# A change to a kernel

A Trainium2 kernel in raw Bass. Each change is traced through the code before it is run; then its result is given, and at the end why.

## The inputs

From the reference program:

~~~python
kernel_name = 'mk_adaln_d1_jaxref_r4_3fa73c'
~~~

The reference program's inputs, by name, type and shape:

~~~text
L0_attn_h_t: float32 [4, 1024, 256]
L0_attn_W_DQ: float32 [256, 32]
L0_attn_b_DQ: float32 [32]
L0_attn_W_UQ: float32 [32, 1024]
L0_attn_b_UQ: float32 [1024]
L0_attn_W_DKV: float32 [256, 32]
L0_attn_b_DKV: float32 [32]
L0_attn_W_UK: float32 [32, 1024]
L0_attn_b_UK: float32 [1024]
L0_attn_W_UV: float32 [32, 1024]
L0_attn_b_UV: float32 [1024]
L0_attn_W_QR: float32 [32, 256]
L0_attn_b_QR: float32 [256]
L0_attn_W_KR: float32 [256, 32]
L0_attn_b_KR: float32 [32]
L0_attn_W_O: float32 [1024, 256]
L0_attn_b_O: float32 [256]
L0_ffn_router_w: float32 [8, 256]
L0_ffn_w1: float32 [8, 256, 1024]
L0_ffn_b1: float32 [8, 1024]
L0_ffn_w2: float32 [8, 1024, 256]
L0_ffn_b2: float32 [8, 256]
L0_c: float32 [4, 256]
L0_wmod: float32 [256, 1536]
~~~

## The kernel

This version passes the check below. Parts that the changes do not touch are left out, as marked.

~~~python
from contextlib import ExitStack
import numpy as np
import concourse.bass as bass
from concourse import mybir
fp32 = mybir.dt.float32
fp16 = mybir.dt.float16
bf16 = mybir.dt.bfloat16
i32 = mybir.dt.int32
u32 = mybir.dt.uint32
ALU = mybir.AluOpType
ACT = mybir.ActivationFunctionType
AX = mybir.AxisListType
P = 128
B, S, D = 4, 1024, 256
H, DK, DC, DR = 8, 128, 32, 32
E, F = 8, 1024
N = B * S
CAP = -(-3 * N // (2 * E))
KD = D // P
ST = S // P
NT = N // P
SLOTS = E * CAP
ET = CAP // P
FT = F // P
HALF = 512
LR = DC + DR
QROWS = 3 * DC + 2
SCALE = float(DK + DR) ** -0.5
# ... lines 29 to 42 stand in the diff
    kept_gates = nc.dram_tensor("kept_gates", [B, 4 * D], fp32).ap()
    ctx = ExitStack()
    with ctx:
        def sem(name):
            return ctx.enter_context(nc.semaphore(name))
        def sb(scope, name, shape, dt=fp32):
            return scope.enter_context(nc.sbuf_tensor(name, shape, dt))
        def ps(scope, name, shape, dt=fp32):
            return scope.enter_context(nc.psum_tensor(name, shape, dt))
        ident = sb(ctx, "ident", [P, P])
        ident16 = sb(ctx, "ident16", [P, P], fp16)
        upto16 = sb(ctx, "upto16", [P, P], fp16)
        ones16 = sb(ctx, "ones16", [P, P], fp16)
        mod = sb(ctx, "mod", [P, B, 4, D])
        GA, SB_, CB, GB = range(4)
        proj = sb(ctx, "proj", [P, KD, D])
        attn_bias = sb(ctx, "attn_bias", [P, D])
        cols = sb(ctx, "cols", [P, 96])
        b1T = cols[:, 0:64].rearrange("p (e f) -> p e f", e=E)
        rwT = cols[:, 64:80].rearrange("p (e k) -> p k e", e=E)
        rev = sb(ctx, "rev", [P, E])
# ... lines 64 to 72 stand in the diff
            eng.wait_ge(const_v, 1)
            for sm, value in waits:
                eng.wait_ge(sm, value)
        inner = ExitStack()
        KA = sb(inner, "KA", [P, N], fp16)
        CQ = sb(inner, "CQ", [QROWS + 1, 2, N], fp16)
        KX = sb(inner, "KX", [QROWS + 1, KRING, S], fp16)
        VV = sb(inner, "VV", [P, NT, VP], fp16)
        V32 = sb(inner, "V32", [P, NT, DC + 1])
# ... lines 82 to 85 left out
        projb = latents.enter_context(nc.sbuf_tensor("projb", [P, B, KD, D], fp32, side="right"))
        one = ExitStack()
        GROUP = 4
        NG = NT // GROUP
        xs = x1
        wk = sb(one, "wk", [P, KD, P])
        wq = sb(one, "wq", [P, KD, 3 * DC])
        bk = sb(one, "bk", [P, 1])
        bq = sb(one, "bq", [3 * DC, 1])
        uq = sb(one, "uq", [QROWS, H * DK])
        qr = sb(one, "qr", [QROWS, H, DR])
        ukv = sb(one, "ukv", [2 * DC, H * DK])
        rows = sb(one, "rows", [96, P])
# ... lines 99 to 105 stand in the diff
        shift_row = sb(one, "shift_row", [B, 2 * D])
        gate_row = sb(one, "gate_row", [B, 4, D])
        shiftT = sb(one, "shiftT", [P, 4, B])
# ... lines 109 to 115 stand in the diff
        rstd = sb(one, "rstd", [P, NT])
        nmr = sb(one, "nmr", [P, NT])
        xn = sb(one, "xn", [P, 4, GROUP, D])
        hT = sb(one, "hT", [P, 2, KD, S])
        sign = sb(one, "sign", [B, 2, D])
        size = sb(one, "size", [B, 2, D])
        gbias = sb(one, "gbias", [P, D])
        t_ps = [ps(one, f"t_ps{n}", [P, HALF]) for n in range(3)]
# ... lines 124 to 132 left out
        const_p = sem("const_p")
# ... lines 134 to 158 left out
        SHIFT, COLUMNS, GATES, UQ, UKV, PROJ, BIAS, FOLD, SIDE = 0, 1, 2, 4, 6, 7, 9, 10, 12
        GATE_STEPS = 5
        with nc.Block() as block:
            @block.sync
            def _(sp):
# ... lines 164 to 186 left out
                    load_x(g)
                sp.wait_ge(gate_steps, GATE_STEPS)
                sp.dma_start(kept_gates, gate_row[:].rearrange("b m d -> b (m d)")).then_inc(gates_kept, 16)
# ... lines 190 to 200 stand in the diff
                    ac.dma_start(dst, src).then_inc(sm, 16)
                load(rows[80:88, :], c.rearrange("b (k p) -> (b k) p", p=P), rows_in)
                load(rows[88:96, :], b_UV.rearrange("(h d) -> h d", d=DK), rows_in)
# ... lines 204 to 255 left out
            def _(pool):
                nc.gpsimd.memset(ident[:], 0.0).then_inc(const_p, 1)
                nc.gpsimd.memset(ident16[:], 0.0).then_inc(const_p, 1)
                nc.gpsimd.memset(upto16[:], 1.0).then_inc(const_p, 1)
                pool.wait_ge(const_p, 3)
                for m in (ident, ident16):
                    nc.gpsimd.affine_select(out=m[:], in_=m[:], compare_op=ALU.not_equal, fill=1.0, base=0,
                                            pattern=[[-1, P]], channel_multiplier=1).then_inc(const_p, 1)
                nc.gpsimd.affine_select(out=upto16[:], in_=upto16[:], compare_op=ALU.is_ge, fill=0.0, base=0,
                                        pattern=[[1, P]], channel_multiplier=-1).then_inc(const_p, 1)
# ... lines 266 to 271 stand in the diff
                def power(g):
# ... lines 273 to 303 stand in the diff
                        nc.vector.bn_stats(stats[:, n, :], xs[:, n, :]).then_inc(ln_v, 1)
                    v.wait_ge(ln_v, g * (2 * GROUP) + GROUP)
                    for n in range(GROUP * g, GROUP * (g + 1)):
                        nc.vector.bn_aggr(mv[:, n, :], stats[:, n, :]).then_inc(ln_v, 1)
                    v.wait_ge(ln_v, (g + 1) * (2 * GROUP))
                    at = slice(g * GROUP, (g + 1) * GROUP)
                    nc.vector.tensor_scalar(vare[:, at], mv[:, at, 1], EPS, None, ALU.add).then_inc(ln_var, 1)
                def shift_of(g):
                    at = slice(g * GROUP, (g + 1) * GROUP)
                    v.wait_ge(ln_rstd, g + 1)
                    nc.vector.scalar_tensor_tensor(nmr[:, at], mv[:, at, 0], -1.0, rstd[:, at], ALU.mult, ALU.mult).then_inc(ln_shift, 1)
                def side_out(n):
                    v.wait_ge(side_ready, n + 1)
                    bank = t_ps[2]
                    if n == SHIFT:
                        nc.vector.tensor_copy(shift_row[:], bank[0:B, :]).then_inc(side_done, 1)
                    elif n == COLUMNS:
                        nc.vector.tensor_copy(shiftT[:, 0:2, :], bank[:, 0:2 * B].rearrange("p (m b) -> p m b", b=B)).then_inc(shift_done, 1)
# ... lines 322 to 354 left out
                def keys_low(b):
                    at = slice(b * S, (b + 1) * S)
# ... lines 357 to 359 left out
                def queries_low(b):
                    at = slice(b * S, (b + 1) * S)
# ... lines 362 to 364 left out
                def take_values(b):
                    v.wait_ge(v_ready, b + 1)
                    tiles = slice(b * ST, (b + 1) * ST)
# ... lines 368 to 406 left out
                nc.vector.tensor_copy(bvrep[:], cols[:, 88:96].unsqueeze(2).broadcast_to([P, H, P])).then_inc(cols_done, 1)
# ... lines 408 to 412 left out
                take_values(0)
                spread(6)
                v.wait_ge(const_p, 9)
# ... lines 416 to 421 stand in the diff
                side_out(PROJ)
                side_out(PROJ + 1)
                shift_of(7)
# ... lines 425 to 440 left out
            def _(te):
                mm = nc.tensor.matmul
                def turn(g):
                    te.wait_ge(ln_xn, GROUP * g + GROUP)
                    for k in range(KD):
# ... lines 446 to 449 left out
                        for t in range(GROUP):
                            last = nc.tensor.transpose(t_ps[k][:, t * P:(t + 1) * P],
                                                       xn[:, g % 4, t, k * P:(k + 1) * P], ident[:])
                        last.then_inc(xT_ready, 1)
                def latent(b, which):
# ... lines 455 to 459 left out
                    for g in range(2):
                        if which == 0:
                            te.wait_ge(hT_ready, 4 * b + 2 * g + 2)
                        for k in range(KD):
                            last = mm(o[0:m, g * HALF:(g + 1) * HALF], w[:, k, :], hT[:, b % 2, k, g * HALF:(g + 1) * HALF],
                                      start=k == 0, stop=k == KD - 1)
                    last.then_inc(kq_ready, 1)
                def values(b):
# ... lines 468 to 470 left out
                    for t in range(ST):
                        last = nc.tensor.transpose(v_ps[:, t, :], KA[:, b * S + t * P:b * S + (t + 1) * P], ident16[:])
                    last.then_inc(v_ready, 1)
                def side(n):
# ... lines 475 to 483 left out
                    if n == COLUMNS:
                        for m in range(4):
                            last = nc.tensor.transpose(bank[:, m * B:(m + 1) * B], shift_row[:, m * P:(m + 1) * P], ident[0:B, 0:B])
                    elif n < UQ:
                        c = 0 if n == SHIFT else n - GATES + 1
                        for k in range(KD):
                            last = mm(bank[0:B, :], silc[:, :, k], wm[:, k, c * HALF:(c + 1) * HALF], start=k == 0, stop=k == KD - 1)
                    elif n < UKV:
                        for h in range(4):
                            last = nc.tensor.transpose(bank[:, h * P:h * P + QROWS], uq[:, (4 * (n - UQ) + h) * DK:(4 * (n - UQ) + h + 1) * DK],
                                                       ident[0:QROWS, 0:QROWS])
                    elif n == UKV:
                        for h in range(H):
                            last = nc.tensor.transpose(bank[:, h * 2 * DC:(h + 1) * 2 * DC], ukv[:, h * DK:(h + 1) * DK],
                                                       ident[0:2 * DC, 0:2 * DC])
                    elif n >= FOLD:
                        for i in range(4):
                            h = 4 * (n - FOLD) + i
                            at = slice(i * P, i * P + QROWS)
                            for r in (0, LR):
                                mm(bank[r:r + DC, at], ukvT[:, h, 0:DC], uqT[:, h, 0:QROWS], start=True, stop=True)
                                last = mm(bank[r + DC:r + LR, at], qr[:, h, :], ident[0:QROWS, 0:QROWS], start=True, stop=True)
# ... lines 506 to 553 left out
        o_n = latents.enter_context(nc.sbuf_tensor("o_n", [P, NT, D], fp32, side="right"))
# ... lines 555 to 599 left out
        with nc.Block() as block:
# ... lines 601 to 718 left out
            def _(v):
# ... lines 720 to 730 left out
                def keys_low(n, f):
                    v.wait_ge(kh_done, 2 * n + f + 1)
                    at = KX[LR:QROWS - 1, n % KRING, f * HALF:(f + 1) * HALF]
# ... lines 734 to 753 left out
        four = ExitStack()
# ... lines 755 to 759 left out
        w2l = sb(four, "w2l", [P, 2, FT, D], fp16)
# ... lines 761 to 764 left out
        w1_high = sem("w1_high")
        w2_high = sem("w2_high")
        w1_low = sem("w1_low")
# ... lines 768 to 777 stand in the diff
        mv3 = sb(three, "mv3", [P, NT, 2])
        var3 = sb(three, "var3", [P, NT])
        rstd3 = sb(three, "rstd3", [P, NT])
        top = sb(three, "top", [P, ST])
        below = sb(three, "below", [P, ST, E])
        ex = sb(three, "ex", [P, ST, E])
        ranked = sb(three, "ranked", [P, ST, E])
        best = sb(three, "best", [P, ST])
        onehot = sb(three, "onehot", [P, ST, E], fp16)
        seen = sb(three, "seen", [P, E])
        earlier = sb(three, "earlier", [P, E], fp16)
        picked = sb(three, "picked", [P, ST, E])
        pos = sb(three, "pos", [P, ST])
        start_of = sb(three, "start_of", [P, ST])
        kept = sb(three, "kept", [P, ST])
# ... lines 793 to 803 stand in the diff
        x1_done = sem("x1_done")
        stat3 = sem("stat3")
        mean3 = sem("mean3")
# ... lines 807 to 809 left out
        divided = sem("divided")
        modulated = sem("modulated")
        turned = sem("turned")
        turned_out = sem("turned_out")
        logits = sem("logits")
# ... lines 815 to 848 stand in the diff
                sp.dma_start(w2f[:], w2_e[1]).then_inc(w2_in, 16)
            @block.scalar
            def _(ac):
                def stage_heads(n):
                    ac.wait_ge(o_turned, n + 1)
                    if n >= 2:
                        ac.wait_ge(projected, n - 1)
                    nc.scalar.activation(stage[:, n % 2, :, :], oT_ps[n % 2][:], ACT.Copy).then_inc(staged, 1)
# ... lines 857 to 863 stand in the diff
                        ac.wait_ge(logits, n - 1)
                    nc.scalar.activation(hsT[:, n % 2, :, :], tr_ps[n % 2][:], ACT.Copy).then_inc(turned_out, 1)
                def exponentials(b):
                    ac.wait_ge(route, b * NROUTE + R_BELOW)
                    if b:
                        ac.wait_ge(route, (b - 1) * NROUTE + R_TOTAL)
                    nc.scalar.activation(ex[:], below[:], ACT.Exp).then_inc(exps3, 1)
                def weight(n):
                    b = n // ST
                    ac.wait_ge(route, b * NROUTE + R_GATE)
                    if b >= 2:
                        ac.wait_ge(gates_out[b % 2], 16)
                    nc.scalar.activation(gb_row[:, b % 2, n % ST, :], mod[:, b, GB, :], ACT.Copy,
                                         scale=gate_of[:, n:n + 1]).then_inc(weighted, 1)
                stage_heads(0)
                for g, j, n in rounds():
                    if n + 1 < NT:
                        stage_heads(n + 1)
                    if 0 <= n - TURN_LAG - 1 < NT:
                        take_turned(n - TURN_LAG - 1)
                    if 0 <= n - SCALE_LAG < NT:
# ... lines 885 to 893 stand in the diff
                ac.wait_ge(w2_in, 16)
                nc.scalar.activation(w2h[:, 0], w2f[:], ACT.Copy).then_inc(w2_high, 1)
            @block.gpsimd
            def _(pool):
                def power(g):
                    at = slice(g * GROUP, (g + 1) * GROUP)
                    pool.wait_ge(var3_done, g + 1)
# ... lines 901 to 929 stand in the diff
                def residual(n):
                    v.wait_ge(projected, n + 1)
                    V.tensor_tensor(x1[:, n, :], a_ps[n % 2][:, 0:D], x1[:, n, :], ALU.add).then_inc(x1_done, 1)
                def spread(n):
                    v.wait_ge(x1_done, n + 1)
                    V.bn_stats(st3[:, n, :], x1[:, n, :]).then_inc(stat3, 1)
                def moments(n):
                    v.wait_ge(stat3, n + 1)
                    V.bn_aggr(mv3[:, n, :], st3[:, n, :]).then_inc(mean3, 1)
                def variances(g):
                    at = slice(g * GROUP, (g + 1) * GROUP)
                    v.wait_ge(mean3, (g + 1) * GROUP)
# ... lines 942 to 948 stand in the diff
                rev_w = rev[:].unsqueeze(1).broadcast_to([P, ST, E])
                first_w = first_slot[:].unsqueeze(1).broadcast_to([P, ST, E])
                def choose(b):
                    lg_ps = lp_ps[b % 2][:, 0, :, :]
                    at = b * NROUTE
                    v.wait_ge(logits, (b + 1) * ST)
                    V.tensor_reduce(top[:], lg_ps, AX.X, ALU.max).then_inc(route, 1)
                    if b:
                        v.wait_ge(exps3, b)
                    v.wait_ge(route, at + 1)
                    V.tensor_tensor(below[:], lg_ps, wide(top[:]), ALU.subtract).then_inc(route, 1)
                    v.wait_ge(route, at + 2)
                    V.scalar_tensor_tensor(ranked[:], below[:], 0.0, rev_w, ALU.is_equal, ALU.mult).then_inc(route, 1)
                    v.wait_ge(route, at + 3)
                    V.tensor_reduce(best[:], ranked[:], AX.X, ALU.max).then_inc(route, 1)
# ... lines 964 to 971 left out
                def place(b):
                    at = b * NROUTE + 7
                    tiles = slice(b * ST, (b + 1) * ST)
                    v.wait_ge(pos_ready, b + 1)
                    V.tensor_tensor(picked[:], lp_ps[b % 2][:, 1, :, :], onehot[:], ALU.mult).then_inc(route, 1)
                    V.tensor_reduce(seen[:], onehot[:].rearrange("p t e -> p e t"), AX.X, ALU.add).then_inc(route, 1)
                    v.wait_ge(route, at + 1)
                    V.tensor_reduce(pos[:], picked[:], AX.X, ALU.add).then_inc(route, 1)
                    v.wait_ge(route, at + 2)
                    if b:
                        V.tensor_tensor(earlier[:], earlier[:], seen[:], ALU.add).then_inc(route, 1)
                    else:
                        V.tensor_copy(earlier[:], seen[:]).then_inc(route, 1)
                    v.wait_ge(route, at + 3)
                    V.tensor_scalar(kept[:], pos[:], float(CAP), None, ALU.is_le).then_inc(route, 1)
                    V.tensor_tensor(slot_f[:], pos[:], start_of[:], ALU.add).then_inc(route, 1)
                    v.wait_ge(exps3, b + 1)
                    V.tensor_reduce(total[:], ex[:], AX.X, ALU.add).then_inc(route, 1)
                    v.wait_ge(route, at + 6)
                    V.scalar_tensor_tensor(moved[:], slot_f[:], trash[:], kept[:], ALU.subtract, ALU.mult).then_inc(route, 1)
# ... lines 992 to 998 stand in the diff
                    if 0 < n <= NT:
                        moments(n - 1)
# ... lines 1001 to 1003 left out
                    if n < NT:
                        spread(n)
                    if j == 1 and routed_at(g) is not None:
# ... lines 1007 to 1012 stand in the diff
                V.tensor_tensor(w2l[:, 0], w2f[:], w2h[:, 0], ALU.subtract).then_inc(w2_low, 1)
            @block.tensor
            def _(te):
                mm = nc.tensor.matmul
                def turn_heads(n):
                    if n >= 2:
                        te.wait_ge(staged, n - 1)
                    for k in range(KD):
                        last = nc.tensor.transpose(oT_ps[n % 2][:, k, :], o_n[:, n, k * P:(k + 1) * P], ident[:])
                    last.then_inc(o_turned, 1)
                def project(n):
# ... lines 1024 to 1026 left out
                    for a in range(KD):
                        last = mm(a_ps[n % 2][:, 0:D], stage[:, n % 2, a, :], projb[:, n // ST, a, :], start=a == 0, stop=a == KD - 1)
                    last.then_inc(projected, 1)
                def turn(n):
                    te.wait_ge(modulated, n + 1)
# ... lines 1032 to 1044 stand in the diff
                def positions(b):
                    te.wait_ge(route, b * NROUTE + R_ONEHOT)
                    pos_ps = lp_ps[b % 2][:, 1, :, :]
                    flat = pos_ps.rearrange("p t e -> p (t e)")
                    mm(flat, upto16[:], onehot[:].rearrange("p t e -> p (t e)"), start=True, stop=False)
                    if b:
                        mm(pos_ps, ones16[:], earlier[:].unsqueeze(1).broadcast_to([P, ST, E]), start=False, stop=False)
                    for t in range(ST - 1):
# ... lines 1053 to 1058 stand in the diff
                    if n + 2 < NT:
                        turn_heads(n + 2)
                    if n < NT:
                        project(n)
                    if 0 <= n - TURN_LAG - 2 < NT:
                        route_logits(n - TURN_LAG - 2)
                    if 0 <= n - TURN_LAG < NT:
# ... lines 1066 to 1076 stand in the diff
        act_h = sb(four, "act_h", [P, FT, CAP], fp16)
        act_l = sb(four, "act_l", [P, FT, CAP], fp16)
        tb = sb(four, "tb", [P, ET, 2 * D])
        yo = sb(four, "yo", [P, ET, D])
        NW = CAP // 2
        TURNS = KD * ET // 4
        xt_ps = [ps(four, f"xt_ps{n}", [P, HALF]) for n in range(2)]
# ... lines 1084 to 1090 stand in the diff
        up_ready = sem("up_ready")
        gelu_done = sem("gelu_done")
        act_high = sem("act_high")
        act_low = sem("act_low")
        y_ready = sem("y_ready")
        y_based = sem("y_based")
        y_gated = sem("y_gated")
        y_whole = sem("y_whole")
# ... lines 1099 to 1138 stand in the diff
                    nc.gpsimd.indirect_dma_start(
                        out=tb[:, s, :], out_offset=None, in_=tbuf,
                        in_offset=bass.IndirectOffsetOnAxis(ap=who(e, s), axis=0),
                        bounds_check=N - 1, oob_is_err=False).then_inc(gathered, 16)
                def send(e, s):
                    pool.wait_ge(y_whole, ET * e + s + 1)
                    nc.gpsimd.indirect_dma_start(
                        out=out_rows, out_offset=bass.IndirectOffsetOnAxis(ap=who(e, s), axis=0),
                        in_=yo[:, s, :], in_offset=None,
                        bounds_check=N - 1, oob_is_err=False).then_inc(returned[s], 16)
                nc.gpsimd.memset(tb[:], 0.0).then_inc(tb_clear, 1)
                pool.wait_ge(tb_clear, 1)
                pool.wait_ge(tokens_out, 16 * 2 * B)
# ... lines 1152 to 1160 stand in the diff
            def _(ac):
                def rows_high(e, r):
                    ac.wait_ge(xt_ready, TURNS * e + r + 1)
                    nc.scalar.activation(xh[:, e % 2, r * HALF:(r + 1) * HALF], xt_ps[(TURNS * e + r) % 2][:],
                                         ACT.Copy).then_inc(xh_done, 1)
# ... lines 1166 to 1173 left out
                def high(e, f):
                    i = FT * e + f
                    if e:
                        ac.wait_ge(y_ready, ET * e)
                    ac.wait_ge(gelu_done, i + 1)
                    nc.scalar.activation(act_h[:, f, :], act_f[:, i % 3, :], ACT.Copy).then_inc(act_high, 1)
                def up_weights_high(e):
                    ac.wait_ge(w1_in, 16 * (e + 1))
                    nc.scalar.activation(w1h[:, e % 2], w1f[:], ACT.Copy).then_inc(w1_high, 1)
                def down_weights_high(e):
                    ac.wait_ge(w2_in, 16 * (e + 1))
                    nc.scalar.activation(w2h[:, e % 2], w2f[:], ACT.Copy).then_inc(w2_high, 1)
                for r in range(TURNS):
                    rows_high(0, r)
                for e in range(E):
                    gelu(e, 0)
                    for f in range(1, FT):
                        gelu(e, f)
                        high(e, f - 1)
                        if e == 0 and f == 4:
                            up_weights_high(1)
                    high(e, FT - 1)
                    if e + 1 < E:
                        for r in range(TURNS):
# ... lines 1198 to 1202 left out
            def _(v):
                V = nc.vector
                def rows_low(e, r):
                    at = slice(r * HALF, (r + 1) * HALF)
                    v.wait_ge(xh_done, TURNS * e + r + 1)
# ... lines 1208 to 1219 left out
                def base(e, s):
# ... lines 1221 to 1226 left out
                    V.tensor_tensor(yo[:, s, :], y_ps[s % 2][:, 0:D], b2w[:, e % 2, :], ALU.add).then_inc(y_based, 1)
                def gate(e, s):
                    i = ET * e + s
                    if s == 0:
                        v.wait_ge(gathered, 16 * ET * (e + 1))
                    v.wait_ge(y_based, i + 1)
                    V.tensor_tensor(yo[:, s, :], yo[:, s, :], tb[:, s, D:2 * D], ALU.mult).then_inc(y_gated, 1)
                def whole(e, s):
                    i = ET * e + s
                    v.wait_ge(y_gated, i + 1)
                    V.tensor_tensor(yo[:, s, :], yo[:, s, :], tb[:, s, 0:D], ALU.add).then_inc(y_whole, 1)
                for r in range(TURNS):
                    rows_low(0, r)
                for e in range(E):
                    for f in range(FT):
                        low(e, f)
                        if f == (1 if e else 4) and e + 1 < E:
                            up_weights_low(e + 1)
                    if e + 1 < E:
                        rows_low(e + 1, 0)
                        rows_low(e + 1, 1)
                    for s in range(ET):
                        base(e, s)
# ... lines 1250 to 1254 left out
                        whole(e, s)
            @block.tensor
            def _(te):
# ... lines 1258 to 1270 stand in the diff
                    if f == 0:
                        te.wait_ge(xl_done, TURNS * (e + 1))
                        te.wait_ge(w1_low, e + 1)
                    if i >= 2:
                        te.wait_ge(gelu_done, i - 1)
                    for w, x, c in ((w1h, xh, 0), (w1h, xl, 1), (w1l, xh, 2)):
                        for k in range(KD):
                            for n in range(2):
                                last = mm(g_ps4[i % 2][:, n, 0:NW], w[:, u, k, f * P:(f + 1) * P],
                                          x[:, u, k * CAP + n * NW:k * CAP + (n + 1) * NW],
                                          start=c == 0 and k == 0, stop=c == 2 and k == KD - 1)
                    last.then_inc(up_ready, 1)
                def down(e, s):
# ... lines 1284 to 1288 left out
                    for f in range(FT):
                        if s == 0:
                            te.wait_ge(act_low, FT * e + f + 1)
                        for x, w, c in ((act_h, w2h, 0), (act_h, w2l, 1), (act_l, w2h, 2)):
                            last = mm(y_ps[s % 2][:, 0:D], x[:, f, s * P:(s + 1) * P], w[:, u, f, :],
# ... lines 1294 to 1325 left out
~~~

## The check

Each version is built for the chip and then run in the instruction-level simulator with its race detector on. The run must end, and the outputs must be finite and agree with the reference within bounds. A version can fail by a data race, a semaphore race, a deadlock, NaN or inf, wrong values, a read of memory that it has not written, or a refusal by the build. The simulator fills memory that was never written with NaN and refuses most reads of bytes that still belong to an earlier tile.

## Change 1, to the kernel above

~~~diff
--- before.py
+++ after.py
@@ -29,14 +29,14 @@
 EPS = 1e-5
 VC = 2 * DC + 1
 VP = 2 * DC + 2
-ROW = D + 4
-NOBODY = 1 << 20
+BLOCKS = E * ET
 KRING = 4
 def adaln_block(nc, h_t, W_DQ, b_DQ, W_UQ, b_UQ, W_DKV, b_DKV, W_UK, b_UK, W_UV, b_UV, W_QR, b_QR,
                 W_KR, b_KR, W_O, b_O, router_w, w1, b1, w2, b2, c, wmod, out):
     x_tiles = h_t.rearrange("b (t p) d -> p (b t) d", p=P)
     out_tiles = out.rearrange("b (t p) d -> p (b t) d", p=P)
-    xbuf = nc.dram_tensor("xbuf", [SLOTS + P, ROW], fp32).ap()
+    token_rows = nc.dram_tensor("token_rows", [N, D], fp32).ap()
+    token_tiles = token_rows.rearrange("(t p) d -> p t d", p=P)
     tbuf = nc.dram_tensor("tbuf", [N, 2 * D], fp32).ap()
     tbuf_tiles = tbuf.rearrange("(t p) d -> p t d", p=P)
     out_rows = out.rearrange("b s d -> (b s) d")
@@ -64,9 +64,11 @@
         first_slot = sb(ctx, "first_slot", [P, E])
         trash = sb(ctx, "trash", [P, 1])
         minus_half = sb(ctx, "minus_half", [P, ST])
+        lane_of = sb(ctx, "lane_of", [P, P])
+        block_of = sb(ctx, "block_of", [P, BLOCKS])
+        token_parts = sb(ctx, "token_parts", [P, 2, NT], i32)
         x1 = sb(ctx, "x1", [P, NT, D])
         gate_of = sb(ctx, "gate_of", [P, NT])
-        zeroed = sem("zeroed")
         const_v = sem("const_v")
         def wait_apart(eng, *waits):
             waits = [(sm, value if isinstance(value, int) else eng.compute_val(value)) for sm, value in waits]
@@ -99,7 +101,7 @@
         wo = sb(one, "wo", [DK, H, D])
         bo = sb(one, "bo", [1, D])
         wm = sb(one, "wm", [P, KD, 6 * D])
-        iota_i = sb(one, "iota_i", [P, 2 * E + 1], i32)
+        iota_i = sb(one, "iota_i", [P, 2 * E + 1 + P + BLOCKS], i32)
         silc = sb(one, "silc", [P, B, KD])
         bvrep = sb(one, "bvrep", [P, H, P])
         onesrow = sb(one, "onesrow", [1, P])
@@ -109,7 +111,6 @@
         uqT = sb(one, "uqT", [P, H, P])
         ukvT = sb(one, "ukvT", [P, H, 2 * DC])
         G = sb(one, "G", [P, H, QROWS])
-        zeros = sb(one, "zeros", [P, 7, ROW])
         stats = sb(one, "stats", [P, NT, 6])
         mv = sb(one, "mv", [P, NT, 2])
         vare = sb(one, "vare", [P, NT])
@@ -190,11 +191,6 @@
                 sp.wait_ge(gates_kept, 16)
                 sp.dma_start(mod[:].rearrange("p b m d -> p (b m d)"),
                              kept_gates.rearrange("(a b) n -> a (b n)", a=1).broadcast_to([P, B * 4 * D])).then_inc(mod_in, 16)
-                sp.wait_ge(const_v, 3)
-                for n in range((SLOTS + P) // (7 * P)):
-                    sp.dma_start(xbuf[n * 7 * P:(n + 1) * 7 * P, :].rearrange("(p r) d -> p (r d)", p=P),
-                                 zeros[:].rearrange("p r d -> p (r d)")).then_inc(zeroed, 16)
-                sp.wait_ge(zeroed, 16 * ((SLOTS + P) // (7 * P)))
             @block.scalar
             def _(ac):
                 def load(dst, src, sm):
@@ -266,6 +262,11 @@
                 nc.gpsimd.iota(iota_i[:, 0:E], pattern=[[-1, E]], base=E, channel_multiplier=0).then_inc(const_p, 1)
                 nc.gpsimd.iota(iota_i[:, E:2 * E], pattern=[[CAP, E]], base=-1, channel_multiplier=0).then_inc(const_p, 1)
                 nc.gpsimd.iota(iota_i[:, 2 * E:2 * E + 1], pattern=[[0, 1]], base=SLOTS, channel_multiplier=1).then_inc(const_p, 1)
+                nc.gpsimd.iota(iota_i[:, 2 * E + 1:2 * E + 1 + P], pattern=[[1, P]], base=0, channel_multiplier=0).then_inc(const_p, 1)
+                nc.gpsimd.iota(iota_i[:, 2 * E + 1 + P:2 * E + 1 + P + BLOCKS], pattern=[[1, BLOCKS]], base=0,
+                               channel_multiplier=0).then_inc(const_p, 1)
+                nc.gpsimd.iota(token_parts[:, 0, :], pattern=[[P, NT]], base=-N, channel_multiplier=0).then_inc(const_p, 1)
+                nc.gpsimd.iota(token_parts[:, 1, :], pattern=[[0, NT]], base=0, channel_multiplier=1).then_inc(const_p, 1)
                 def fill(n, dst, value):
                     pool.wait_ge(const_p, n)
                     nc.gpsimd.memset(dst, value).then_inc(const_p, 1)
@@ -273,31 +274,28 @@
                     at = slice(g * GROUP, (g + 1) * GROUP)
                     pool.wait_ge(ln_var, g + 1)
                     nc.gpsimd.tensor_tensor(rstd[:, at], vare[:, at], minus_half[:, 0:GROUP], ALU.pow).then_inc(ln_rstd, 1)
-                fill(9, ones16[:], 1.0)
-                fill(10, onesrow[:], 1.0)
-                fill(11, VV[:, :, 2 * DC:VP], 1.0)
-                pool.wait_ge(const_p, 12)
+                fill(13, ones16[:], 1.0)
+                fill(14, onesrow[:], 1.0)
+                fill(15, VV[:, :, 2 * DC:VP], 1.0)
+                pool.wait_ge(const_p, 16)
                 pool.wait_ge(const_v, 1)
                 power(0)
                 pool.wait_ge(ln_rstd, 1)
-                fill(12, KX[3 * DC:QROWS + 1, :, :], -1.0)
-                pool.wait_ge(const_p, 13)
+                fill(16, KX[3 * DC:QROWS + 1, :, :], -1.0)
+                pool.wait_ge(const_p, 17)
                 power(1)
                 pool.wait_ge(ln_rstd, 2)
-                fill(13, CQ[3 * DC:QROWS, 0, :], 1.0)
-                pool.wait_ge(const_p, 14)
+                fill(17, CQ[3 * DC:QROWS, 0, :], 1.0)
+                pool.wait_ge(const_p, 18)
                 power(2)
                 pool.wait_ge(ln_rstd, 3)
-                fill(14, V32[:, :, DC:DC + 1], 1.0)
-                pool.wait_ge(const_p, 15)
+                fill(18, V32[:, :, DC:DC + 1], 1.0)
+                pool.wait_ge(const_p, 19)
                 for g in range(3, NG):
                     power(g)
             @block.vector
             def _(v):
                 nc.vector.memset(minus_half[:], -0.5).then_inc(const_v, 1)
-                nc.vector.memset(zeros[:], 0.0).then_inc(const_v, 1)
-                v.wait_ge(const_v, 2)
-                nc.vector.memset(zeros[:].bitcast(i32)[:, :, D:D + 1], NOBODY).then_inc(const_v, 1)
                 def spread(g):
                     v.wait_ge(x_in[g], 16)
                     for n in range(GROUP * g, GROUP * (g + 1)):
@@ -416,6 +414,8 @@
                 nc.vector.tensor_copy(rev[:], iota_i[:, 0:E])
                 nc.vector.tensor_copy(first_slot[:], iota_i[:, E:2 * E])
                 nc.vector.tensor_copy(trash[:], iota_i[:, 2 * E:2 * E + 1])
+                nc.vector.tensor_copy(lane_of[:], iota_i[:, 2 * E + 1:2 * E + 1 + P])
+                nc.vector.tensor_copy(block_of[:], iota_i[:, 2 * E + 1 + P:2 * E + 1 + P + BLOCKS])
                 shift_of(6)
                 keys_low(1)
                 spread(7)
@@ -768,10 +768,23 @@
         w2_low = sem("w2_low")
         tokens_out = sem("tokens_out")
         gates_out = [sem(f"gates_out{n}") for n in range(2)]
-        scattered = sem("scattered")
+        rows_out = [sem(f"rows_out{b}") for b in range(B)]
+        collected = sem("collected")
+        xb_clear = sem("xb_clear")
+        xb_in = [sem(f"xb_in{n}") for n in range(ET)]
+        xb = sb(four, "xb", [P, ET, D])
+        slot_token = sb(four, "slot_token", [P, BLOCKS], u32)
+        def who(e, s):
+            return slot_token[:, e * ET + s:e * ET + s + 1]
+        def rows_of(e, s):
+            nc.gpsimd.indirect_dma_start(
+                out=xb[:, s, :], out_offset=None, in_=token_rows,
+                in_offset=bass.IndirectOffsetOnAxis(ap=who(e, s), axis=0),
+                bounds_check=N - 1, oob_is_err=False).then_inc(xb_in[s], 16)
+        HS = 3 * ST
         three = ExitStack()
         stage = sb(three, "stage", [P, 2, KD, P])
-        hs = sb(three, "hs", [P, NT, ROW])
+        hs = sb(three, "hs", [P, HS, D])
         gb_row = sb(three, "gb_row", [P, 2, ST, D])
         hsT = sb(three, "hsT", [P, 2, KD, P])
         st3 = sb(three, "st3", [P, NT, 6])
@@ -793,11 +806,17 @@
         slot_f = sb(three, "slot_f", [P, ST])
         moved = sb(three, "moved", [P, ST])
         total = sb(three, "total", [P, ST])
-        to_slot = sb(three, "to_slot", [P, NT], u32)
+        to_slot = sb(three, "to_slot", [P, ST], i32)
+        block_at = sb(three, "block_at", [P, ST], i32)
+        lane_at = sb(three, "lane_at", [P, ST])
+        block_hot = sb(three, "block_hot", [P, ST, BLOCKS], fp16)
+        token_hot = sb(three, "token_hot", [P, 2, ST, BLOCKS], fp16)
+        lane_hot = sb(three, "lane_hot", [P, ST, P], fp16)
         oT_ps = [ps(three, f"oT_ps{n}", [P, KD, P]) for n in range(2)]
         a_ps = [ps(three, f"a_ps{n}", [P, HALF]) for n in range(2)]
         tr_ps = [ps(three, f"tr_ps{n}", [P, KD, P]) for n in range(2)]
-        lp_ps = [ps(three, f"lp_ps{n}", [P, 2, ST, E]) for n in range(2)]
+        lp_ps = [ps(three, f"lp_ps{n}", [P, 3, ST, E]) for n in range(2)]
+        table_f = sb(three, "table_f", [P, 2, BLOCKS])
         o_turned = sem("o_turned")
         staged = sem("staged")
         projected = sem("projected")
@@ -815,34 +834,40 @@
         exps3 = sem("exps3")
         route = sem("route")
         pos_ready = sem("pos_ready")
-        numbered = sem("numbered")
+        tabled = sem("tabled")
         weighted = sem("weighted")
-        NROUTE = 17
-        R_BELOW, R_ONEHOT, R_TOTAL, R_GATE, R_SLOTS = 2, 5, 14, 16, 17
+        NROUTE = 22
+        R_BELOW, R_ONEHOT, R_TOTAL, R_GATE, R_TOKENS = 2, 5, 14, 16, 22
         GROUP = 4
         NG = NT // GROUP
-        SCALE_LAG, TURN_LAG, SCATTER_LAG = 6, 8, 20
+        SCALE_LAG, TURN_LAG, WEIGHT_LAG = 6, 8, 20
         def rounds():
             for g in range(NG + 3):
                 for j in range(GROUP):
                     yield g, j, GROUP * g + j
         def routed_at(g):
             return g // 2 - 2 if g % 2 == 0 and g >= 4 else None
+        def tabled_at(g):
+            return g // 2 - 2 if g % 2 == 1 and g >= 5 else None
         with nc.Block() as block:
             @block.sync
             def _(sp):
                 sp.dma_start(w1f[:], w1_e[0]).then_inc(w1_in, 16)
                 sp.dma_start(w2f[:], w2_e[0]).then_inc(w2_in, 16)
+                def gates(b):
+                    sp.wait_ge(weighted, (b + 1) * ST)
+                    sp.dma_start(tbuf_tiles[:, b * ST:(b + 1) * ST, D:2 * D], gb_row[:, b % 2, :, :]).then_inc(gates_out[b % 2], 16)
                 for b in range(B):
                     tiles = slice(b * ST, (b + 1) * ST)
                     sp.wait_ge(x1_done, (b + 1) * ST)
                     sp.dma_start(out_tiles[:, tiles, :], x1[:, tiles, :]).then_inc(tokens_out, 16)
                     sp.dma_start(tbuf_tiles[:, tiles, 0:D], x1[:, tiles, :]).then_inc(tokens_out, 16)
-                    if b:
-                        sp.wait_ge(weighted, b * ST)
-                        sp.dma_start(tbuf_tiles[:, (b - 1) * ST:b * ST, D:2 * D], gb_row[:, (b - 1) % 2, :, :]).then_inc(gates_out[(b - 1) % 2], 16)
-                sp.wait_ge(weighted, B * ST)
-                sp.dma_start(tbuf_tiles[:, (B - 1) * ST:B * ST, D:2 * D], gb_row[:, (B - 1) % 2, :, :]).then_inc(gates_out[(B - 1) % 2], 16)
+                    if b >= 2:
+                        gates(b - 2)
+                    sp.wait_ge(modulated, (b + 1) * ST)
+                    sp.dma_start(token_tiles[:, tiles, :], hs[:, b * ST % HS:b * ST % HS + ST, :]).then_inc(rows_out[b], 16)
+                for b in range(B - 2, B):
+                    gates(b)
                 sp.wait_ge(w1_low, 1)
                 sp.dma_start(w1f[:], w1_e[1]).then_inc(w1_in, 16)
                 sp.wait_ge(w2_low, 1)
@@ -857,7 +882,7 @@
                 def divide(n):
                     ac.wait_ge(rstd3_done, n // GROUP + 1)
                     ac.wait_ge(centred, n + 1)
-                    nc.scalar.activation(hs[:, n, 0:D], hs[:, n, 0:D], ACT.Copy, scale=rstd3[:, n:n + 1]).then_inc(divided, 1)
+                    nc.scalar.activation(hs[:, n % HS, :], hs[:, n % HS, :], ACT.Copy, scale=rstd3[:, n:n + 1]).then_inc(divided, 1)
                 def take_turned(n):
                     ac.wait_ge(turned, n + 1)
                     if n >= 2:
@@ -885,9 +910,9 @@
                         divide(n - SCALE_LAG)
                     if j == 1 and routed_at(g) is not None:
                         exponentials(routed_at(g))
-                    if n - SCATTER_LAG >= 0:
-                        weight(n - SCATTER_LAG)
-                for n in range(NT + 3 * GROUP - SCATTER_LAG, NT):
+                    if n - WEIGHT_LAG >= 0:
+                        weight(n - WEIGHT_LAG)
+                for n in range(NT + 3 * GROUP - WEIGHT_LAG, NT):
                     weight(n)
                 ac.wait_ge(w1_in, 16)
                 nc.scalar.activation(w1h[:, 0], w1f[:], ACT.Copy).then_inc(w1_high, 1)
@@ -901,29 +926,19 @@
                     nc.gpsimd.tensor_tensor(rstd3[:, at], var3[:, at], minus_half[:, 0:GROUP], ALU.pow).then_inc(rstd3_done, 1)
                 def modulate(n):
                     pool.wait_ge(divided, n + 1)
-                    nc.gpsimd.tensor_tensor(hs[:, n, 0:D], hs[:, n, 0:D], mod[:, n // ST, SB_, :], ALU.add).then_inc(modulated, 1)
-                def scatter(n):
-                    if n == 0:
-                        pool.wait_ge(numbered, 2)
-                        pool.wait_ge(zeroed, 16 * ((SLOTS + P) // (7 * P)))
-                    if n % ST == 0:
-                        pool.wait_ge(route, n // ST * NROUTE + R_SLOTS)
-                        pool.wait_ge(modulated, n + ST)
-                    nc.gpsimd.indirect_dma_start(
-                        out=xbuf, out_offset=bass.IndirectOffsetOnAxis(ap=to_slot[:, n:n + 1], axis=0),
-                        in_=hs[:, n, :], in_offset=None).then_inc(scattered, 16)
-                nc.gpsimd.memset(hs[:, :, D:ROW], 0.0).then_inc(numbered, 1)
-                pool.wait_ge(numbered, 1)
-                nc.gpsimd.iota(hs[:].bitcast(i32)[:, :, D], pattern=[[P, NT]], base=0, channel_multiplier=1).then_inc(numbered, 1)
+                    nc.gpsimd.tensor_tensor(hs[:, n % HS, :], hs[:, n % HS, :], mod[:, n // ST, SB_, :], ALU.add).then_inc(modulated, 1)
+                nc.gpsimd.memset(xb[:], 0.0).then_inc(xb_clear, 1)
                 for g, j, n in rounds():
                     if j == 0 and 0 < g <= NG:
                         power(g - 1)
                     if 0 <= n - SCALE_LAG < NT:
                         modulate(n - SCALE_LAG)
-                    if 0 <= n - SCATTER_LAG:
-                        scatter(n - SCATTER_LAG)
-                for n in range(NT + 3 * GROUP - SCATTER_LAG, NT):
-                    scatter(n)
+                pool.wait_ge(xb_clear, 1)
+                for b in range(B):
+                    pool.wait_ge(rows_out[b], 16)
+                pool.wait_ge(collected, B)
+                for s in range(ET):
+                    rows_of(0, s)
             @block.vector
             def _(v):
                 V = nc.vector
@@ -942,7 +957,9 @@
                     V.tensor_scalar(var3[:, at], mv3[:, at, 1], EPS, None, ALU.add).then_inc(var3_done, 1)
                 def centre(n):
                     v.wait_ge(mean3, n + 1)
-                    V.scalar_tensor_tensor(hs[:, n, 0:D], x1[:, n, :], mv3[:, n, 0:1], mod[:, n // ST, CB, :],
+                    if n == HS:
+                        v.wait_ge(rows_out[0], 16)
+                    V.scalar_tensor_tensor(hs[:, n % HS, :], x1[:, n, :], mv3[:, n, 0:1], mod[:, n // ST, CB, :],
                                            ALU.subtract, ALU.mult).then_inc(centred, 1)
                 def wide(ap):
                     return ap.unsqueeze(2).broadcast_to([P, ST, E])
@@ -992,7 +1009,30 @@
                     v.wait_ge(route, at + 7)
                     V.reciprocal(gate_of[:, tiles], total[:]).then_inc(route, 1)
                     v.wait_ge(route, at + 8)
-                    V.tensor_scalar(to_slot[:, tiles], moved[:], trash[:], None, ALU.add).then_inc(route, 1)
+                    V.tensor_scalar(to_slot[:], moved[:], trash[:], None, ALU.add).then_inc(route, 1)
+                    v.wait_ge(route, at + 10)
+                    V.tensor_single_scalar(block_at[:], to_slot[:], 7, ALU.logical_shift_right).then_inc(route, 1)
+                    v.wait_ge(route, at + 11)
+                    V.scalar_tensor_tensor(lane_at[:], block_at[:], -float(P), to_slot[:], ALU.mult, ALU.add).then_inc(route, 1)
+                    if b:
+                        v.wait_ge(tabled, b)
+                    V.tensor_tensor(block_hot[:], block_of[:].unsqueeze(1).broadcast_to([P, ST, BLOCKS]),
+                                    block_at[:].unsqueeze(2).broadcast_to([P, ST, BLOCKS]), ALU.is_equal).then_inc(route, 1)
+                    v.wait_ge(route, at + 12)
+                    V.tensor_tensor(lane_hot[:], lane_of[:].unsqueeze(1).broadcast_to([P, ST, P]),
+                                    lane_at[:].unsqueeze(2).broadcast_to([P, ST, P]), ALU.is_equal).then_inc(route, 1)
+                    v.wait_ge(route, at + 13)
+                    V.tensor_tensor(token_hot[:], block_hot[:].unsqueeze(1).broadcast_to([P, 2, ST, BLOCKS]),
+                                    token_parts[:, :, tiles].unsqueeze(3).broadcast_to([P, 2, ST, BLOCKS]), ALU.mult).then_inc(route, 1)
+                def collect(b):
+                    found = lp_ps[b % 2][:, 2, :, :].rearrange("p t e -> p (t e)")[:, 0:BLOCKS]
+                    v.wait_ge(tabled, b + 1)
+                    if b == 0:
+                        V.tensor_scalar(table_f[:, 0, :], found, float(N), None, ALU.add).then_inc(collected, 1)
+                    else:
+                        v.wait_ge(collected, b)
+                        to = table_f[:, b % 2, :] if b < B - 1 else slot_token[:]
+                        V.tensor_tensor(to, found, table_f[:, (b - 1) % 2, :], ALU.add).then_inc(collected, 1)
                 for g, j, n in rounds():
                     if n < NT:
                         residual(n)
@@ -1007,6 +1047,9 @@
                         choose(routed_at(g))
                     if j == 3 and routed_at(g) is not None:
                         place(routed_at(g))
+                    if j == 3 and tabled_at(g) is not None:
+                        collect(tabled_at(g))
+                collect(B - 1)
                 v.wait_ge(w1_high, 1)
                 V.tensor_tensor(w1l[:, 0], w1f[:], w1h[:, 0], ALU.subtract).then_inc(w1_low, 1)
                 v.wait_ge(w2_high, 1)
@@ -1032,13 +1075,14 @@
                     if n >= 2:
                         te.wait_ge(turned_out, n - 1)
                     for k in range(KD):
-                        last = nc.tensor.transpose(tr_ps[n % 2][:, k, :], hs[:, n, k * P:(k + 1) * P], ident[:])
+                        last = nc.tensor.transpose(tr_ps[n % 2][:, k, :], hs[:, n % HS, k * P:(k + 1) * P], ident[:])
                     last.then_inc(turned, 1)
                 def route_logits(n):
                     b, t = n // ST, n % ST
                     te.wait_ge(turned_out, n + 1)
                     if t == 0 and b >= 2:
                         te.wait_ge(route, (b - 1) * NROUTE)
+                        te.wait_ge(collected, b - 1)
                     for k in range(KD):
                         last = mm(lp_ps[b % 2][:, 0, t, :], hsT[:, n % 2, k, :], rwT[:, k, :], start=k == 0, stop=k == KD - 1)
                     last.then_inc(logits, 1)
@@ -1053,6 +1097,14 @@
                         last = mm(pos_ps[:, t + 1:ST, :], ones16[:], onehot[:, t, :].unsqueeze(1).broadcast_to([P, ST - 1 - t, E]),
                                   start=False, stop=t == ST - 2)
                     last.then_inc(pos_ready, 1)
+                def table(b):
+                    te.wait_ge(route, b * NROUTE + R_TOKENS)
+                    found = lp_ps[b % 2][:, 2, :, :].rearrange("p t e -> p (t e)")[:, 0:BLOCKS]
+                    for t in range(ST):
+                        for part in range(2):
+                            last = mm(found, lane_hot[:, t, :], token_hot[:, part, t, :],
+                                      start=t == 0 and part == 0, stop=t == ST - 1 and part == 1)
+                    last.then_inc(tabled, 1)
                 turn_heads(0)
                 turn_heads(1)
                 for g, j, n in rounds():
@@ -1066,11 +1118,12 @@
                         turn(n - TURN_LAG)
                     if j == 2 and routed_at(g) is not None:
                         positions(routed_at(g))
+                    if j == 2 and tabled_at(g) is not None:
+                        table(tabled_at(g))
+                table(B - 1)
         three.close()
         latents.close()
-        XB = 3
         b2w = sb(four, "b2w", [P, 2, D])
-        xb = sb(four, "xb", [P, XB, ET, ROW])
         xh = sb(four, "xh", [P, 2, KD * CAP], fp16)
         xl = sb(four, "xl", [P, 2, KD * CAP], fp16)
         act_f = sb(four, "act_f", [P, 3, CAP])
@@ -1084,7 +1137,6 @@
         g_ps4 = [ps(four, f"g_ps{n}", [P, 2, HALF]) for n in range(2)]
         y_ps = [ps(four, f"y_ps{n}", [P, HALF]) for n in range(2)]
         b2_in = [sem(f"b2_in{n}") for n in range(2)]
-        xb_in = [sem(f"xb_in{n}") for n in range(XB)]
         xt_ready = sem("xt_ready")
         xh_done = sem("xh_done")
         xl_done = sem("xl_done")
@@ -1099,40 +1151,25 @@
         gathered = sem("gathered")
         returned = [sem(f"returned{s}") for s in range(ET)]
         tb_clear = sem("tb_clear")
-        xb_e = xbuf[0:SLOTS, :].rearrange("(e s p) d -> e p s d", p=P, s=ET)
         with nc.Block() as block:
             @block.sync
             def _(sp):
-                def rows_of(e):
-                    if e >= XB:
-                        sp.wait_ge(xt_ready, TURNS * (e - XB + 1))
-                        for s in range(ET):
-                            sp.wait_ge(returned[s], 16 * (e - XB + 1))
-                    sp.dma_start(xb[:, e % XB, :, :], xb_e[e]).then_inc(xb_in[e % XB], 16)
                 def offset_of(e):
                     if e >= 2:
                         sp.wait_ge(y_based, ET * (e - 1))
                     sp.dma_start(b2w[:, e % 2, :], b2[e:e + 1, :].broadcast_to([P, D])).then_inc(b2_in[e % 2], 16)
-                sp.wait_ge(scattered, 16 * NT)
-                rows_of(0)
                 offset_of(0)
-                rows_of(1)
                 offset_of(1)
-                rows_of(2)
                 for e in range(2, E):
                     sp.wait_ge(w1_low, e)
                     sp.dma_start(w1f[:], w1_e[e]).then_inc(w1_in, 16)
                     sp.wait_ge(w2_low, e)
                     sp.dma_start(w2f[:], w2_e[e]).then_inc(w2_in, 16)
                     offset_of(e)
-                    if e + 1 < E:
-                        rows_of(e + 1)
                 for s in range(ET):
                     sp.wait_ge(returned[s], 16 * E)
             @block.gpsimd
             def _(pool):
-                def who(e, s):
-                    return xb[:, e % XB, s, D:D + 1].bitcast(u32)
                 def fetch(e, s):
                     if e:
                         pool.wait_ge(y_whole, ET * (e - 1) + s + 1)
@@ -1152,9 +1189,12 @@
                 for n in range(2):
                     pool.wait_ge(gates_out[n], 16 * B // 2)
                 for e in range(E):
-                    pool.wait_ge(xb_in[e % XB], 16 * (e // XB + 1))
                     for s in range(ET):
                         fetch(e, s)
+                    if e + 1 < E:
+                        pool.wait_ge(xt_ready, TURNS * (e + 1))
+                        for s in range(ET):
+                            rows_of(e + 1, s)
                     for s in range(ET):
                         send(e, s)
             @block.scalar
@@ -1258,13 +1298,14 @@
                 mm = nc.tensor.matmul
                 def turn(e, r):
                     i = TURNS * e + r
-                    te.wait_ge(xb_in[e % XB], 16 * (e // XB + 1))
+                    for s in ((0, 1, 2, 3), (4, 5), ())[r]:
+                        te.wait_ge(xb_in[s], 16 * (e + 1))
                     if i >= 2:
                         te.wait_ge(xl_done, i - 1)
                     for n in range(4 * r, 4 * r + 4):
                         k, s = n // ET, n % ET
                         last = nc.tensor.transpose(xt_ps[i % 2][:, (n % 4) * P:(n % 4 + 1) * P],
-                                                   xb[:, e % XB, s, k * P:(k + 1) * P], ident[:])
+                                                   xb[:, s, k * P:(k + 1) * P], ident[:])
                     last.then_inc(xt_ready, 1)
                 def up(e, f):
                     u, i = e % 2, FT * e + f
~~~

### Trace

1. Hunks. Constants: `CAP = 192`? `-(-3*4096 // 16) = 768`, so `CAP = 768`, `ET = 6`, `SLOTS = 6144`, `BLOCKS = 48`, `TURNS = 3`, `NT = 32`, `HS = 24`.
- `xbuf` goes; DRAM `token_rows` [4096, 256] arrives.
- New SBUF `lane_of`, `block_of`, `token_parts` (i32); `zeroed` goes.
- `iota_i` widens to 193 columns; `zeros`, its memsets and DMAs go.
- Four new iotas on `const_p`; the `fill` counts move up by 4.
- Two new vector copies out of `iota_i`.
- New `rows_out`, `collected`, `xb_clear`, `xb_in[0..5]`, `xb`, `slot_token`, `rows_of`; `hs` becomes a ring of 24.
- New one-hot tiles; `lp_ps` gains a third section; `NROUTE` 17 to 22.
- The sync queue stores `hs` to `token_rows`; `gates(b)` lags by two batches.
- Pool loses `scatter`, gains the `xb` memset and `rows_of(0, s)`.
- Vector gains five route steps and `collect`; tensor gains `table`.
- Phase four gathers `xb` per expert; `turn` waits per `s`.

2. `const_p` counts on Pool. The three memsets give 1 to 3, the three `affine_select` give 4 to 6, the three old iotas give 7, 8, 9. The four new iotas give 10 (`lane` columns 17:145), 11 (`block` columns 145:193), 12 and 13 (`token_parts`). `fill(13, ones16...)` waits for 13 and gives 14; the fills then run to 16, 17, 18, 19, matching the edited waits. Pool's own chain is consistent.

3. Are the new vector copies ordered after the new iotas? The only printed wait ahead of them is line 415, outside the diff and so unchanged: `v.wait_ge(const_p, 9)`. Then follow the three old copies and
`nc.vector.tensor_copy(lane_of[:], iota_i[:, 2 * E + 1:2 * E + 1 + P])` and
`nc.vector.tensor_copy(block_of[:], iota_i[:, 2 * E + 1 + P:...])`.
The first needs `const_p >= 10`, the second `const_p >= 11`. A wait for 9 is met without them.

4. Does another wait carry the order? Pool increments `ln_rstd` in `power(0)` only after `pool.wait_ge(const_p, 16)`. Vector's `shift_of(g)` does `v.wait_ge(ln_rstd, g + 1)`. Directly after the copies comes `shift_of(6)`, then later `shift_of(7)`; before them stand `take_values(0)` and `spread(6)`. `take_values(0)` waits on `v_ready`, which tensor raises after transposing `KA` of batch 0; that follows the latent matmuls, `hT`, the turn of `xn` under `ln_xn`, and so the normalisation from `rstd`. The calls `shift_of(0..5)` are in left-out lines, but the dependence of `v_ready` on `rstd` places vector behind `ln_rstd >= 1`, hence behind `const_p >= 16`. The suspicion of step 3 closes through that chain. Waits on `const_p` by other engines are left out; `ones16` moves from count 10 to 14 and `onesrow` from 11 to 15, and a tensor wait kept at its old value cannot be seen. `const_v` now only reaches 1, and the printed waits ask for 1.

5. Route counts, with `at = b*22 + 7`. `picked` at+1, `seen` +2, `pos` +3, `earlier` +4, `kept` +5, `slot_f` +6, `total` +7 (14, `R_TOTAL`), `moved` +8, `gate_of` +9 (16, `R_GATE`), `to_slot` +10, `block_at` +11, `lane_at` +12, `block_hot` +13, `lane_hot` +14, `token_hot` +15 = 22 = `R_TOKENS`. Each reader waits for its writer: +10 before the shift, +11 before `lane_at` and `block_hot`, +12 before `lane_hot`, +13 before `token_hot`. `v.wait_ge(tabled, b)` stands before the three tiles that `table(b-1)` reads are rewritten.

6. Values. `token_parts[:,0,n] = 128n - 4096`, multiples of 128 of size at most 4096, exact in fp16; part 1 is the partition, 0 to 127. A filled slot sums to `token - 4096`, plus `float(N)` gives the token. An empty slot gives 4096, above `bounds_check=N - 1`, and is skipped. Dropped tokens go to slot `6144 + p`, block 48, which matches no entry of `block_of` (0 to 47). Slot `e*768 + s*128 + p` has block `6e + s`, as `who(e, s)` indexes. The shift is int32 in and out; the other new ops read i32 through the fp32 path, all below 2^24.

7. PSUM. `lp_ps` is 3*8*8*4 = 768 bytes, inside one 2 KiB bank. `table(b)` starts with `start=True`, which by the Trainium skill's "PSUM — Partial Sum Buffer" clears the bits of the whole bank but no data; no group is open there, since `positions(b)` is closed. `table(b)` waits route 22(b+1), after vector's reads in `choose(b)` and `place(b)`. `collect(b)` waits `tabled >= b+1`. Logits of batch b+2 into the same bank wait `collected >= b+1`. Each of `route_logits`, `positions` and `table` of batch b+1 uses the other bank.

8. Cycles. Rounds cover g = 0..10, n to 43. Routing of b is at g = 2b+4, tabling at g = 2b+5 for b = 0..2, and b = 3 after the loop. `route_logits(16)` is issued at n = 26; `collect(0)` runs at n = 23 after `table(0)` at n = 22. `route_logits(24)` at n = 34 needs `collect(1)` at n = 31. `place(1)` at n = 27 needs `tabled >= 1` from n = 22. On sync, `rows_out[0]` needs `x1_done >= 8` and `modulated >= 8` (n = 13), well before the centre of tile 24. `gates(0)` at b = 2 needs `weighted >= 8` (n = 27); `weight(16)` at n = 36 needs that DMA, issued after `x1_done >= 24`. `gates(1)` follows `x1_done >= 32` and `weighted >= 16` (n = 35); `weight(24)` comes after the loop. No cycle forms.

9. The `hs` ring. `centre(24..31)` rewrites slots 0..7. The DMA read is closed by `v.wait_ge(rows_out[0], 16)`. Is tensor's `turn(m)` read of slot m done before `centre(m+24)`? `turn(m)` is at round m+8 <= 15. `choose(0)` at n = 17 waits `logits >= 8`, each behind `turned_out`, which is behind `turned`; so turns 0..7 completed before vector passes n = 17. `centre(24)` needs `mean3 >= 25`, from round 25 on. Ordered.

10. DMAs left at scope end. `rows_out[0..3]` are all awaited by Pool before `rows_of(0, s)`, so `hs` is read out and `token_rows` is written. `xb` and `slot_token` live in `four`, so the gathers may stay in flight across `three.close()`. `pool.wait_ge(collected, B)` orders the read of `slot_token`; `xb_clear` orders the memset, which keeps skipped rows finite.

11. Phase four. `turn(e, 0)` reads s = 0..3, `turn(e, 1)` reads s = 4, 5 (k = 0) and 0, 1 (k = 1), `turn(e, 2)` reads s = 2..5; the waits cover each. `rows_of(e+1, s)` waits `xt_ready >= 3(e+1)`, after all reads of expert e, and each `xb_in[s]` has one DMA in flight. Does `turn(e+1)` starve? Its gathers follow `fetch(e, ·)`, which wait on `y_whole` of e-1, and precede `send(e, ·)`. Vector's `rows_low(e+1, 0)` comes before `base(e, s)` and needs those gathers. The tensor order is left out; `gate(e, 0)` already needs `fetch(e)`, and a `turn(e+1)` ahead of the last `down(e-1)` would be one blocking arrangement.

12. Space. Phase three: `hs` falls from 33280 to 24576 bytes; new are `xb` 6144, `block_hot` 768, `token_hot` 1536, `lane_hot` 2048 and small tiles, a net growth near 3 KiB. Phase four's `xb` falls from 18720 to 6144. The total cannot be formed.

13. Weighing. No printed line leads to a certain fault. The riskiest new access is the copy into `block_of` behind `v.wait_ge(const_p, 9)`, closed by `v.wait_ge(ln_rstd, g + 1)` after `pool.wait_ge(const_p, 16)`. Remaining risks, in order: a build refusal of the mixed-dtype or 4-D broadcast vector operands or of space, a stale `const_p` wait in left-out lines, a tensor order in phase four. The forecast is a pass.

Verdict before the run: it passes the check (chance of passing: 62 in 100).

### Result

The version failed with a data race.

~~~text
RaceCondition: Single-core race (core 0)
WRITE(act_l) without proper synchronization with prior op READ(gb_row) that updates gates_out1 to 32, but this WRITE only waited on gates_out1 >= 16. The prior op is SDMA packets on HWDGE queue of SP (qSPDynamicHW) engines 0,1,2,3,4,5,6,7,8,9,10,11,12,13,14,15 (#77 on engine 0).
Prior Instruction I-10973 :  SP DMACopy wait:S[weighted]>=32 out=[dt.float32@tbuf_set+1573120:[[512, 128], [65536, 8], [1, 256]]] in=[dt.float32@gb_row_set+2048:[[4096, 128], [256, 8], [1, 256]]] queue=qSPDynamicHW mode=Copy oob_is_err=True cce_op=AluOpType.bypass single_packet=False ant_dge_precooked=True  update:S[gates_out1]+=16
Current Instruction I-13586 : DVE TensorTensor wait:S[act_high]>=1 out=[dt.float16@act_l_set:[[6144, 128], [1, 768]]] in=[dt.float32@act_f_set:[[2304, 128], [1, 768]], dt.float16@act_h_set:[[6144, 128], [1, 768]]] op=AluOpType.subtract  update:S[act_low]++1
~~~

## Trying a fix

The SP DMA of `gates(3)` reads slot 1 of `gb_row` and raises `gates_out1` to 32; the DVE write of `act_l` knows only 16, the count `weight` waits for. From the start of `three`, `gb_row` fills bytes 26624 to 43008, `act_h` 23552 to 35840 and `act_l` 35840 to 48128. Before the change, the `xb` load followed the gates on the SP queue, so its `xb_in` came after their reads. Moving it to the Pool gathers of `rows_of(0, s)` removed that order; Pool's wait for 32 stands after their issue. Both `gates_out` semaphores are waited for at 32, since `act_h` also covers slot 0, read by `gates(2)`. Ahead of the gathers, one pair of waits reaches every later writer through `xb_in` and `xt_ready`.

~~~diff
--- before.py
+++ after.py
@@ -938,4 +938,6 @@
                     pool.wait_ge(rows_out[b], 16)
                 pool.wait_ge(collected, B)
+                for n in range(2):
+                    pool.wait_ge(gates_out[n], 16 * B // 2)
                 for s in range(ET):
                     rows_of(0, s)
~~~

Each `gates_out` gets two DMAs, so 32 is reachable. They depend on `weighted` and SP, neither of which needs anything Pool does after these waits, so no cycle forms. The order passes through the gathers, `xb_in`, `xt_ready` and the activations to `act_h` and `act_l`. The waits in the next block stay true, and no space is added. What remains is a fault later in phase four, in the gathers or the unseen tensor order; a pass is likely. Chance of passing: 84 in 100.

The patched version passed the check.

The run confirms that full `gates_out` counts ahead of the gathers clear the check; the patched version was not run on a chip. It cures the fault and keeps the change, but expert 0's gathers can no longer overlap the last gates stores. A wait in tensor's `turn(0, 0)` would free them. "every later writer through `xb_in`" is too wide: the `tb` memset and the `b2w` load bypass it, but they miss `gb_row`.

## Why change 1 failed

The rule, from the Trainium skill's "DMA: Bandwidth & Descriptors": a DMA's own semaphore shows that it has finished only at its full count. A buffer it reads is free behind that count, or behind the full count of a later DMA that follows it in the same rings on every engine it uses. By the same page each engine's increment lands only after that engine's earlier writes. That is what made the removed sync load's completion cover the store ahead of it.

On a chip nothing orders the pair either, so a late store would copy `act_l` bytes into batch 3's gates in `tbuf`.

The trace in hindsight. Step 10, "DMAs left at scope end", checked only `rows_out[0..3]` and the `xb` gathers. It skipped `for b in range(B - 2, B): gates(b)`, whose source `gb_row` lives in `three`. Step 8 followed `gates(0)` and `gates(1)` for cycles only. The trace assumed that every store out of `three` had finished before phase four wrote.

Step 1's "Phase four gathers `xb` per expert" did not list the removed sync `rows_of(e)` and the order it gave. Step 13's finding of no certain fault from printed lines therefore missed this unordered pair.

The counts in steps 2, 5, 8 and 12 recount correctly, except that step 5 speaks of "the three tiles that `table(b-1)` reads": it reads two, `lane_hot` and `token_hot`, and `block_hot` is read by Vector alone. That slip plays no part in the failure. The `const_p` suspicion and the other listed risks did not stop the patched version, which leaves those lines alone.

To carry over. When a change moves or removes the load that starts the next phase, list every DMA that still reads a buffer of the scope being closed. For each, find what orders its reads before the first writes to the same bytes after the close, such as a wait for its full semaphore count, or for that of a later DMA behind it in the same rings on every engine it uses.
